# A change to a kernel

A Trainium2 kernel in raw Bass for eight cores. Each change is traced through the code before it is run; then its result is given, and at the end why.

## The inputs

From the reference program:

~~~python
kernel_name = 'mk_rec_standalone_d1_rec_r8_22a765'
~~~

The reference program's inputs, by name, type and shape, before any split over the cores:

~~~text
r_numeric_feats: float32 [1024, 13]
r_user_input: int32 [1024]
r_item_input: int32 [1024]
r_categorical_feats: int32 [1024, 26]
L0_rec_user_emb: float32 [12500, 64]
L0_rec_item_emb: float32 [12500, 64]
L0_rec_cat_tables: float32 [26, 1250, 64]
L0_rec_num_W: float32 [13, 64]
L0_rec_num_b: float32 [13, 64]
L0_rec_Wc: float32 [4, 2624, 2624]
L0_rec_bc: float32 [4, 2624]
L0_rec_W0: float32 [2624, 1024]
L0_rec_b0: float32 [1024]
L0_rec_Wh: float32 [3, 1024, 1024]
L0_rec_bh: float32 [3, 1024]
L0_rec_Wf: float32 [3648, 1]
L0_rec_bf: float32 [1]
~~~

## The kernel

This version passes the check below.

~~~python
import concourse.bass as bass
from concourse import mybir
from contextlib import ExitStack
P = 128
CORES = 8
BATCH = 1024
EMB, N_NUM, N_CAT, VOCAB, N_ROWS = 64, 13, 26, 1250, 12500
D = (2 + N_NUM + N_CAT) * EMB
MLP = 1024
NF = N_CAT + 2
FULL = D // P
HALF = D - FULL * P
HT = MLP // P
NUM0, CAT0 = 2 * EMB, (2 + N_NUM) * EMB
NUM_TILES = (CAT0 - NUM0 + P - 1) // P
L3_COLS = D + 2
SLOT = 2640
RAW, HEADS = 7, 4
BANK = 512
BLOCK = 32
FW_ROWS = P - 2
DENSE_BANK, TURN_BANK = 6, 7
CROSS = [438, 438, 436, 438, 438, 436]
CROSS_L3 = [438, 438, 438, 438, 438, 436]
N_CROSS = 6
XB = 438
LOOKED_UP = [0] + list(range(CAT0, D, P))
X0_GROUPS = [(0, 4), (4, 8), (8, 12), (12, 14)]
X_GROUPS = [(4 * q, 4 * q + 4) for q in range(5)] + [(20, 21)]
H_GROUPS = [(0, 4), (4, 8)]
N_GATHERS = [8, 8, 8, 4]
class Phase:
    def __init__(self, name, weight, source, chunks, bank0, tiles, col0=0, half=None, spans=(), cuts=None, loads=None):
        self.name, self.weight, self.source, self.chunks, self.bank0 = name, weight, source, chunks, bank0
        self.cols, self.col0, self.tiles, self.half = sum(chunks), col0, tiles, half
        self.at = [sum(chunks[:c]) for c in range(len(chunks) + 1)]
        self.n_tiles, self.n_chunks = len(tiles), len(chunks)
        self.spans = [(0, len(chunks))] * (len(tiles) - len(spans)) + list(spans)
        self.first_closing = len(tiles) - max(1, len(spans))
        self.cuts, self.loads = cuts or {}, loads or {}
    def closes(self, t):
        return t >= self.first_closing
    def width(self, t):
        if t == self.half:
            return self.at[self.n_chunks // 2]
        c0, c1 = self.spans[t]
        return self.at[c1] - self.at[c0]
    def pieces(self, t):
        n, w = len(self.tiles[t]), self.width(t)
        if n > 1 and t in self.cuts:
            return [(j * w, (j + 1) * w) for j in range(n)]
        if t in self.cuts:
            ends = [self.at[c] for c in self.cuts[t]]
            return list(zip([0] + ends[:-1], ends))
        return [(0, n * w)]
    def transfers(self, t):
        return self.pieces(t) if t in self.loads else [(0, len(self.tiles[t]) * self.width(t))]
def singles(rows, first=0):
    return [[(row, first + k)] for k, row in enumerate(rows)]
NUM_ROWS = list(range(NUM0, CAT0, P))
ALL_ROWS, H_ROWS = list(range(0, D, P)), list(range(0, MLP, P))
NUM_ORDER = singles(NUM_ROWS[:5]) + [[(NUM_ROWS[6], 6)], [(NUM_ROWS[5], 5)]]
X_ORDER = singles(ALL_ROWS[:19]) + [[(ALL_ROWS[20], 20)], [(ALL_ROWS[19], 19)]]
UP = singles(LOOKED_UP)
UP_FIVES = [[s for (s,) in UP[a:b]] for a, b in ((0, 5), (5, 10), (10, 14))]
H_FOURS = [[s for (s,) in singles(H_ROWS)[a:b]] for a, b in H_GROUPS]
NUM_PAIRS = [[(NUM_ROWS[k], k), (NUM_ROWS[k + 1], k + 1)] for k in (0, 2, 4)]
L3_LAST = [s for (s,) in UP[-3:]]
L3_SPANS = [(0, 2), (2, 4), (4, 5), (5, 6)]
TWOS = [2, 4, 6]
PHASES = [
    Phase("NM", ("w0", 0), "num", [BANK, BANK], DENSE_BANK, NUM_PAIRS[:2] + [[(NUM_ROWS[6], 6)], NUM_PAIRS[2]], half=2),
    Phase("N0", ("wc", 0), "num", CROSS, 0, NUM_ORDER, half=5, cuts={6: TWOS}),
    Phase("L0", ("wc", 0), "x0", CROSS, 0, UP, cuts={13: TWOS}),
    Phase("Ma", ("w0", 0), "x0", [BANK], DENSE_BANK, UP_FIVES),
    Phase("Mb", ("w0", 0), "x0", [BANK], DENSE_BANK, UP_FIVES, col0=BANK),
    Phase("L1", ("wc", 1), "x1", CROSS, 0, X_ORDER, half=19, cuts={20: TWOS}),
    Phase("H0a", ("wh", 0), "h0", [BANK], DENSE_BANK, H_FOURS),
    Phase("H0b", ("wh", 0), "h0", [BANK], DENSE_BANK, H_FOURS, col0=BANK),
    Phase("L2", ("wc", 2), "x2", CROSS, 0, X_ORDER, half=19, cuts={20: TWOS}),
    Phase("H1a", ("wh", 1), "h1", [BANK], DENSE_BANK, H_FOURS),
    Phase("H1b", ("wh", 1), "h1", [BANK], DENSE_BANK, H_FOURS, col0=BANK),
    Phase("N3", ("w3t", 0), "num", CROSS_L3, 0, NUM_ORDER, half=5, cuts={6: TWOS}),
    Phase("H2a", ("wh", 2), "h2", [BANK], DENSE_BANK, H_FOURS),
    Phase("H2b", ("wh", 2), "h2", [BANK], DENSE_BANK, H_FOURS, col0=BANK),
    Phase("L3", ("w3t", 0), "y", CROSS_L3, 0, UP[:-3] + [L3_LAST] * 4, spans=L3_SPANS,
          cuts={10: TWOS, 11: 0, 12: 0, 13: 0, 14: 0}, loads={11, 12, 13, 14})]
PH = {ph.name: ph for ph in PHASES}
INSIDE = {("L1", 7): "Mb", ("L2", 7): "H0b", ("N3", 2): "H1b", ("L3", 3): "H2b"}
ORDER = ["N0", "NM", "L0", "Ma", "L1", "H0a", "L2", "H1a", "N3", "H2a", "L3"]
TILES = []
for _name in ORDER:
    for _t in range(PH[_name].n_tiles):
        if (_name, _t) in INSIDE:
            TILES += [(PH[INSIDE[(_name, _t)]], _k) for _k in range(PH[INSIDE[(_name, _t)]].n_tiles)]
        TILES.append((PH[_name], _t))
PIECES_BEFORE, PE_BEFORE, AT_STREAM = [0], [0], [0]
for _ph, _t in TILES:
    PIECES_BEFORE.append(PIECES_BEFORE[-1] + len(_ph.pieces(_t)))
    PE_BEFORE.append(PE_BEFORE[-1] + (_ph.spans[_t][1] - _ph.spans[_t][0] if _ph.closes(_t) else 1))
    AT_STREAM.append(AT_STREAM[-1] + P * len(_ph.tiles[_t]) * _ph.width(_t))
IN_LOADS = [i for i, (_ph, _t) in enumerate(TILES) if len(_ph.transfers(_t)) > 1]
BIAS_ROW0, _row = {}, 0
for _name, _n in (("M", 8), ("L0", 21), ("L3", 21), ("L1", 21), ("L2", 21), ("H", 24), ("wf", 8)):
    BIAS_ROW0[_name] = _row
    _row += _n
N_BIAS_ROWS = _row
L1_AT, L2_AT, H_AT = 0, 32, 64
N_HB = 8
HB = {"H0a": 0, "H0b": 1, "H1a": 2, "H1b": 3, "H2a": 4, "H2b": 5, "wf": 6}
TURNS = {("N0", 6): [("x0", 0)], ("L0", 2): [("x0", 1)], ("L0", 5): [("x0", 2)], ("L0", 8): [("x0", 3)],
         ("Ma", 2): [("x1", 0)], ("L1", 1): [("x1", 1)], ("L1", 3): [("x1", 2)], ("L1", 5): [("x1", 3)],
         ("Mb", 0): [("x1", 4)], ("L1", 8): [("x1", 5)], ("L1", 10): [("h0", 0)], ("L1", 12): [("h0", 1)],
         ("L2", 0): [("x2", 0)], ("L2", 2): [("x2", 1)], ("L2", 4): [("x2", 2)], ("L2", 6): [("x2", 3)],
         ("H0b", 0): [("x2", 4)], ("L2", 8): [("x2", 5)], ("L2", 11): [("h1", 0)], ("L2", 13): [("h1", 1)],
         ("N3", 3): [("h2", 0)], ("N3", 5): [("h2", 1)]}
PLACES = [(ph.name, t) for ph, t in TILES]
def later(at, n):
    return PLACES[PLACES.index(at) + n]
SPLIT_AFTER = {("N0", 6): 1, ("Ma", 2): 1, ("L1", 1): 1, ("L2", 0): 0, ("L2", 2): 1}
SPLITS = {later(at, SPLIT_AFTER.get(at, 2)): groups for at, groups in TURNS.items()}
SPLITS.update({("L1", 15): [("y", 0)], ("L1", 17): [("y", 1)], ("L1", 19): [("y", 2)], ("L2", 9): [("y", 3)]})
IN_TURN = [g for ph, t in TILES for g in TURNS.get((ph.name, t), [])]
X_OUT = {("Ma", 2): "L0", ("L2", 0): "L1", ("N3", 0): "L2"}
X_DONE = {"L0": 0, "L1": N_CROSS, "L2": 2 * N_CROSS}
RELU_OUT = {("L1", 1): "Ma", ("L1", 8): "Mb", ("L2", 1): "H0a", ("L2", 8): "H0b", ("H1b", 0): "H1a", ("N3", 3): "H1b"}
RELU_NO = {"Ma": 1, "Mb": 2, "H0a": 3, "H0b": 4, "H1a": 5, "H1b": 6}
BANK_AFTER = {"Mb": 1, "H1b": 5, "H2a": 6}
LOGIT_OUT = {("L3", 2): [6], ("L3", 6): [7], ("L3", 14): [0, 1]}
LOGIT_AT_END = [2, 3, 4, 5]
FW_HEADS = {("NM", 1): "N0", ("L0", 1): "NM", ("H2a", 1): "N3"}
FW_RESTS = {("NM", 2): "N0", ("L0", 1): "NM", ("H2a", 1): "N3"}
FW_NO = {"N0": 0, "NM": 6, "N3": 8}
LATE_RESTS, AFTER_LATE_RESTS = ("H2a", 1), ("L3", 0)
NUM_PE, NUM_OUT = ("N0", 1), ("N0", 3)
BIAS_HEADS, BIAS_RESTS, V_SPLIT = ("N0", 0), ("N0", 0), ("N0", 2)
SCALE_F = ("L2", 16)
SPREAD_PE = {("L2", 12): 0, ("L2", 15): 1}
SPREAD_OUT = {("L2", 14): 0, ("L2", 17): 1}
ONES_X = ("N3", 1)
SP_BIAS_OUT, SP_FW_BIAS, SP_ROWS, SP_L3_BIAS = 12, 18, 20, 86
SMALL_AT, _col = {}, 0
for _name, _n in (("idx", NF), ("idx_c", 3 * NF), ("f", NUM_TILES * BLOCK), ("bias", P), ("ident", P), ("v", P),
                  ("marks", N_HB), ("wfc", len(LOOKED_UP)), ("f_wf", NUM_TILES)):
    SMALL_AT[_name] = (_col, _col + _n)
    _col += _n
SMALL_COLS = _col
def groups_of(kind):
    return X0_GROUPS if kind in ("x0", "y") else H_GROUPS if kind[0] == "h" else X_GROUPS
def group_holding(kind, pos):
    return [q for q, (a, b) in enumerate(groups_of(kind)) if a <= pos < b][0]
def chunk_reaching(pos):
    return [c for c in range(N_CROSS) if sum(CROSS[:c + 1]) >= min((pos + 1) * P, D)][0] + 1
def pe_after(i):
    return PE_BEFORE[i + 1]
def chunk_done(name, c):
    for i, (ph, t) in enumerate(TILES):
        if ph.name == name and ph.closes(t) and ph.spans[t][0] <= c < ph.spans[t][1]:
            return PE_BEFORE[i] + c - ph.spans[t][0] + 1
def build(nc, stream, table, small_in, fold, out):
    f32, f32r, i32 = mybir.dt.float32, mybir.dt.float32r, mybir.dt.int32
    ALU, ACT = mybir.AluOpType, mybir.ActivationFunctionType
    bias_dram = nc.dram_tensor("bias_parts", (2, N_BIAS_ROWS * P), f32, kind="Internal").ap()
    n_up = len(LOOKED_UP)
    with ExitStack() as ctx:
        def sb(name, shape, dt=f32):
            return ctx.enter_context(nc.sbuf_tensor(name, shape, dt))
        def sem(name):
            return ctx.enter_context(nc.semaphore(name))
        raw = sb("raw", [P, RAW, SLOT])
        w_lo = nc.alloc_sbuf_tensor_at("w_lo", [P, RAW, SLOT], f32r, offset=nc.sbuf_base - RAW * SLOT * 4)
        w_hi = sb("w_hi", [P, HEADS, SLOT], f32r)
        x0, x = sb("x0", [P, D]), sb("x", [P, D + HALF])
        h = sb("h", [P, MLP])
        st_hi = {"x0": sb("x0T_hi", [P, n_up, P], f32r), "x": sb("xT_hi", [P, FULL + 1, P], f32r),
                 "h": sb("hT_hi", [P, HT, P], f32r)}
        st_lo = {"x0": sb("x0T_lo", [P, n_up, P], f32r), "x": sb("xT_lo", [P, FULL + 1, P], f32r),
                 "h": sb("hT_lo", [P, HT, P], f32r)}
        small = sb("small", [P, SMALL_COLS])
        def part_of(name):
            return small[:, SMALL_AT[name][0]:SMALL_AT[name][1]]
        f_raw = part_of("f").rearrange("p (t c) -> p t c", c=BLOCK)
        f_blocks = sb("f_blocks", [P, NUM_TILES, 4, BLOCK], f32r)
        f_wf, v_raw, v = part_of("f_wf"), part_of("v"), sb("v", [P, P], f32r)
        fw_dense = st_hi["h"][:].rearrange("p t c -> p (t c)")
        fw_cross = st_hi["x"][:].rearrange("p t c -> p (t c)")
        wfh = sb("wfh", [P, MLP])
        y_tmp = wfh[:, 0:BANK]
        wfc, ident = part_of("wfc"), part_of("ident")
        num_fold, feat = h[0:N_NUM + 1, 0:N_NUM * EMB], h[0:N_NUM + 1, N_NUM * EMB:N_NUM * EMB + P]
        bias, bias_hi, bias_lo = part_of("bias"), sb("bias_hi", [P, P], f32r), sb("bias_lo", [P, P], f32r)
        rows = sb("rows", [P, BANK], f32r)
        marks, sel = part_of("marks"), sb("sel", [P, N_HB, P], f32r)
        idx, idx_ok = part_of("idx").bitcast(i32), sb("idx_ok", [P, NF], i32)
        idx_c, idx_f = part_of("idx_c").rearrange("p (k n) -> p k n", k=3), sb("idx_f", [P, 3, NF])
        part, res = sb("part", [P, 8]), sb("res", [1, P])
        one, warm = sb("one", [1, 1]), sb("warm", [1, 1])
        ps = ctx.enter_context(nc.psum_tensor("ps", [P, 8, BANK], f32))
        s_small, s_fold, s_idx_ok = sem("s_small"), sem("s_fold"), sem("s_idx_ok")
        s_f_hi, s_f, s_f_scaled = sem("s_f_hi"), sem("s_f"), sem("s_f_scaled")
        s_v_hi, s_v = sem("s_v_hi"), sem("s_v")
        s_bias_split, s_bias_out = sem("s_bias_split"), sem("s_bias_out")
        s_fw_bias, s_l3_bias, s_rows = sem("s_fw_bias"), sem("s_l3_bias"), sem("s_rows")
        s_sel, s_one = sem("s_sel"), sem("s_one")
        s_spread, s_wfh = sem("s_spread"), sem("s_wfh")
        s_num_mm, s_num = sem("s_num_mm"), sem("s_num")
        s_gather = [sem(f"s_gather{q}") for q in range(len(N_GATHERS))]
        s_raw = [sem(f"s_raw{r}") for r in range(RAW)]
        s_load = {(i, n): sem(f"s_load{i}_{n}") for i in IN_LOADS
                  for n in range(len(TILES[i][0].transfers(TILES[i][1])))}
        s_hi, s_lo, s_pe = sem("s_hi"), sem("s_lo"), sem("s_pe")
        kinds = ("x0", "x1", "h0", "x2", "h1", "h2")
        s_turned = {k: sem(f"s_turned_{k}") for k in kinds}
        s_head = {k: sem(f"s_head_{k}") for k in kinds + ("y",)}
        s_rest = {k: sem(f"s_rest_{k}") for k in kinds + ("y",)}
        s_fw_hi, s_fw = sem("s_fw_hi"), sem("s_fw")
        s_x, s_relu = sem("s_x"), sem("s_relu")
        s_y_sum, s_y = sem("s_y_sum"), sem("s_y")
        s_part, s_logit, s_res, s_stored = sem("s_part"), sem("s_logit"), sem("s_res"), sem("s_stored")
        s_chain = sem("s_chain")
        block = ctx.enter_context(nc.Block())
        def slot(buf, i, a, b, where=slice(0, P)):
            return buf[where, i % buf.shape[1], a:b]
        def loaded(i, piece):
            if i in IN_LOADS:
                return s_load[(i, piece)], 16
            return s_raw[i % RAW], 16 * len([j for j in range(i % RAW, i + 1, RAW) if j not in IN_LOADS])
        def stationary(kind):
            return "x0" if kind in ("x0", "y") else kind[0]
        @block.sync
        def _(sp):
            sp.dma_start(small[:], small_in).then_inc(s_small, 16)
            for i, (ph, t) in enumerate(TILES):
                if i == SP_BIAS_OUT:
                    sp.wait_ge(s_bias_split, 2)
                    for part_no, b in enumerate((bias_hi, bias_lo)):
                        sp.dma_start(bias_dram[part_no].rearrange("(p c) -> p c", c=P),
                                     b[0:N_BIAS_ROWS].bitcast(f32)).then_inc(s_bias_out, 16)
                if i == SP_FW_BIAS:
                    sp.wait_ge(s_bias_out, 32)
                    for name, fw, n in (("M", fw_dense, MLP), ("L0", fw_cross, D)):
                        r0 = BIAS_ROW0[name] * P
                        sp.dma_start(fw[FW_ROWS:P, 0:n].bitcast(f32), bias_dram[:, r0:r0 + n]).then_inc(s_fw_bias, 16)
                if i == SP_ROWS:
                    for name, p0, n, w in (("L1", L1_AT, N_CROSS, XB), ("L2", L2_AT, N_CROSS, XB), ("H", H_AT, N_HB, BANK)):
                        r0 = BIAS_ROW0[name] * P
                        for part_no in range(2):
                            sp.dma_start(rows[p0 + part_no * n:p0 + (part_no + 1) * n, 0:w].bitcast(f32),
                                         bias_dram[part_no, r0:r0 + n * w].rearrange("(c k) -> c k", k=w)
                                         ).then_inc(s_rows, 16)
                if i >= RAW:
                    sp.wait_ge(s_pe, pe_after(i - RAW))
                if i == SP_L3_BIAS:
                    r0 = BIAS_ROW0["L3"] * P
                    sp.dma_start(fw_cross[FW_ROWS:P, 0:L3_COLS].bitcast(f32), bias_dram[:, r0:r0 + L3_COLS]
                                 ).then_inc(s_l3_bias, 16)
                for n, (a, b) in enumerate(ph.transfers(t)):
                    src = stream[AT_STREAM[i] + P * a:AT_STREAM[i] + P * b].rearrange("(p c) -> p c", p=P)
                    sp.dma_start(slot(raw, i, a, b), src).then_inc(loaded(i, n)[0], 16)
            sp.wait_ge(s_res, 1)
            sp.dma_start(out.rearrange("p c -> c p"), res[:]).then_inc(s_stored, 16)
            sp.wait_ge(s_stored, 16)
        @block.gpsimd
        def _(pool):
            pool.wait_ge(s_idx_ok, 1)
            def gather(q, j, at):
                nc.gpsimd.indirect_dma_start(
                    out=x0[:, at:at + EMB], out_offset=None, in_=table,
                    in_offset=bass.IndirectOffsetOnAxis(ap=idx_ok[:, j:j + 1], axis=0)).then_inc(s_gather[q], 16)
            gather(0, N_CAT, 0)
            gather(0, N_CAT + 1, EMB)
            for j in range(N_CAT):
                gather((j + 2) // 8, j, CAT0 + j * EMB)
            pool.wait_ge(s_relu, RELU_NO["Mb"])
            for q, (a, b) in enumerate(X0_GROUPS):
                if q > 0:
                    pool.wait_ge(s_rest["y"], q)
                heads, rests = (s["x0"][:, a:b, :].rearrange("p t c -> p (t c)") for s in (st_hi, st_lo))
                nc.gpsimd.tensor_tensor(y_tmp[:, 0:(b - a) * P], heads, rests, ALU.add).then_inc(s_y_sum, 1)
        def fw_chunk(name, c):
            ph = PH[name]
            return ps[:, ph.bank0 + c, 0:ph.chunks[c]], (fw_dense if name == "NM" else fw_cross)[:, ph.at[c]:ph.at[c + 1]]
        @block.scalar
        def _(act):
            def f_heads():
                for b in (0, 2, 3):
                    ins = nc.scalar.copy(f_blocks[:, :, b, :], f_raw)
                ins.then_inc(s_f_hi, 1)
            def split_heads(kind, q):
                a, b = groups_of(kind)[q]
                if kind == "y":
                    z = y_tmp[:, 0:(b - a) * P]
                    act.wait_ge(s_y_sum, q + 1)
                    for j in range(b - a):
                        tile = z[:, j * P:(j + 1) * P]
                        ins = nc.scalar.activation(tile, tile, ACT.Copy, scale=wfc[:, a + j:a + j + 1])
                    ins.then_inc(s_y, 1)
                    act.wait_ge(s_y, q + 1)
                else:
                    z = ps[:, TURN_BANK, 0:(b - a) * P]
                    act.wait_ge(s_turned[kind], q + 1)
                nc.scalar.copy(st_hi[stationary(kind)][:, a:b, :].rearrange("p t c -> p (t c)"), z).then_inc(s_head[kind], 1)
            act.dma_start(h[0:N_NUM + 1, 0:N_NUM * EMB + P], fold).then_inc(s_fold, 16)
            act.wait_ge(s_one, 1)
            nc.scalar.activation(warm[:], one[:], ACT.Sigmoid)
            act.wait_ge(s_small, 16)
            f_heads()
            for i, (ph, t) in enumerate(TILES):
                at = (ph.name, t)
                if at == BIAS_HEADS:
                    nc.scalar.copy(bias_hi[0:N_BIAS_ROWS], bias[0:N_BIAS_ROWS]).then_inc(s_bias_split, 1)
                if at == V_SPLIT:
                    nc.scalar.copy(v[:], v_raw).then_inc(s_v_hi, 1)
                if at == NUM_OUT:
                    act.wait_ge(s_num_mm, 2)
                    nc.scalar.copy(x0[:, NUM0:NUM0 + 416], ps[:, DENSE_BANK, 0:416]).then_inc(s_num, 1)
                if at in FW_HEADS:
                    for c in range(PH[FW_HEADS[at]].n_chunks):
                        z, kept = fw_chunk(FW_HEADS[at], c)
                        act.wait_ge(s_pe, chunk_done(FW_HEADS[at], c))
                        nc.scalar.copy(kept[0:FW_ROWS], z[0:FW_ROWS]).then_inc(s_fw_hi, 1)
                if at in RELU_OUT:
                    name = RELU_OUT[at]
                    col0 = PH[name].col0
                    act.wait_ge(s_pe, chunk_done(name, 0))
                    nc.scalar.activation(h[:, col0:col0 + BANK], ps[:, DENSE_BANK, :], ACT.Relu).then_inc(s_relu, 1)
                for kind, q in SPLITS.get(at, []):
                    split_heads(kind, q)
                if at == SCALE_F:
                    act.wait_ge(s_f_scaled, 1)
                    f_heads()
                if at in SPREAD_OUT:
                    c = SPREAD_OUT[at]
                    act.wait_ge(s_rest["y"], len(X0_GROUPS))
                    act.wait_ge(s_spread, c + 1)
                    nc.scalar.copy(wfh[:, c * BANK:(c + 1) * BANK], ps[:, DENSE_BANK, :]).then_inc(s_wfh, 1)
                if i >= HEADS:
                    act.wait_ge(s_pe, pe_after(i - HEADS))
                n_loaded = 0
                for n, (a, b) in enumerate(ph.pieces(t)):
                    if n == 0 or i in IN_LOADS:
                        act.wait_ge(*loaded(i, n))
                    nc.scalar.copy(slot(w_hi, i, a, b), slot(raw, i, a, b)).then_inc(s_hi, 1)
            act.wait_ge(s_logit, 1)
            nc.scalar.activation(res[:], ps[0:1, TURN_BANK, 0:P], ACT.Sigmoid).then_inc(s_res, 1)
        @block.vector
        def _(dve):
            n_chain = [0]
            def link(ins):
                n_chain[0] += 1
                ins.then_inc(s_chain, 1)
                dve.wait_ge(s_chain, n_chain[0])
            def f_rests(times):
                dve.wait_ge(s_f_hi, times)
                nc.vector.tensor_tensor(f_blocks[:, :, 1, :], f_raw, f_blocks[:, :, 0, :], ALU.subtract
                                        ).then_inc(s_f, 1)
            def split_rests(kind, q):
                a, b = groups_of(kind)[q]
                z = ps[:, TURN_BANK, 0:(b - a) * P] if kind != "y" else y_tmp[:, 0:(b - a) * P]
                heads, rests = (s[stationary(kind)][:, a:b, :].rearrange("p t c -> p (t c)") for s in (st_hi, st_lo))
                dve.wait_ge(s_head[kind], q + 1)
                nc.vector.tensor_tensor(rests, z, heads, ALU.subtract).then_inc(s_rest[kind], 1)
            def x_read_out(layer, c):
                a, b = PH[layer].at[c], PH[layer].at[c + 1]
                z = ps[:, c, 0:b - a]
                dve.wait_ge(s_pe, chunk_done(layer, c))
                if layer == "L0":
                    dve.wait_ge(s_num, 2)
                if c == N_CROSS - 1 and layer != "L2":
                    nc.vector.scalar_tensor_tensor(x[:, D:D + HALF], z[:, b - a - HALF:], 1.0, x0[:, D - HALF:D],
                                                   ALU.add, ALU.mult)
                nc.vector.scalar_tensor_tensor(x[:, a:b], z, 1.0, x0[:, a:b], ALU.add, ALU.mult).then_inc(s_x, 1)
            def dense_logit(name):
                ph = PH[name]
                w = wfh[:, ph.col0:ph.col0 + BANK]
                k = N_CROSS + ph.col0 // BANK
                dve.wait_ge(s_wfh, 2)
                dve.wait_ge(s_pe, chunk_done(name, 0))
                nc.vector.scalar_tensor_tensor(w, ps[:, DENSE_BANK, :], 0.0, w, ALU.max, ALU.mult,
                                               accum_out=part[:, k:k + 1]).then_inc(s_part, 1)
            def cross_logit(c):
                ph = PH["L3"]
                a, b = ph.at[c], ph.at[c + 1]
                if c == 0:
                    dve.wait_ge(s_x, 3 * N_CROSS)
                dve.wait_ge(s_pe, chunk_done("L3", c))
                nc.vector.scalar_tensor_tensor(x[:, a:b], ps[:, c, 0:b - a], 1.0, x[:, a:b],
                                               ALU.mult, ALU.mult, accum_out=part[:, c:c + 1]).then_inc(s_part, 1)
            nc.vector.memset(one[:], 1.0).then_inc(s_one, 1)
            dve.wait_ge(s_small, 16)
            size, top, base = (idx_c[:, k] for k in range(3))
            n, wrap, at_row = (idx_f[:, k] for k in range(3))
            link(nc.vector.tensor_copy(n, idx))
            link(nc.vector.scalar_tensor_tensor(wrap, n, 0.0, size, ALU.is_lt, ALU.mult))
            link(nc.vector.tensor_tensor(at_row, n, wrap, ALU.add))
            link(nc.vector.scalar_tensor_tensor(n, at_row, 0.0, top, ALU.max, ALU.min))
            nc.vector.tensor_tensor(idx_ok[:], n, base, ALU.add).then_inc(s_idx_ok, 1)
            f_rests(1)
            for i, (ph, t) in enumerate(TILES):
                at = (ph.name, t)
                if at == BIAS_RESTS:
                    dve.wait_ge(s_bias_split, 1)
                    nc.vector.tensor_tensor(bias_lo[0:N_BIAS_ROWS], bias[0:N_BIAS_ROWS], bias_hi[0:N_BIAS_ROWS],
                                            ALU.subtract).then_inc(s_bias_split, 1)
                    nc.vector.tensor_copy(sel[:], marks.unsqueeze(2).to_broadcast([P, N_HB, P])).then_inc(s_sel, 1)
                if at == V_SPLIT:
                    dve.wait_ge(s_v_hi, 1)
                    v_rest = v[3 * BLOCK:FW_ROWS]
                    nc.vector.tensor_tensor(v_rest, v_raw[3 * BLOCK:FW_ROWS], v_rest, ALU.subtract).then_inc(s_v, 1)
                if at == NUM_OUT:
                    dve.wait_ge(s_num_mm, 2)
                    nc.vector.tensor_copy(x0[:, NUM0 + 416:CAT0], ps[:, TURN_BANK, 0:416]).then_inc(s_num, 1)
                if at in FW_RESTS:
                    for c in range(PH[FW_RESTS[at]].n_chunks):
                        z, kept = fw_chunk(FW_RESTS[at], c)
                        block2 = slice(2 * BLOCK, 3 * BLOCK)
                        dve.wait_ge(s_fw_hi, FW_NO[FW_RESTS[at]] + c + 1)
                        nc.vector.tensor_tensor(kept[block2], z[block2], kept[block2], ALU.subtract).then_inc(s_fw, 1)
                if at in X_OUT:
                    for c in range(N_CROSS):
                        x_read_out(X_OUT[at], c)
                for kind, q in SPLITS.get(at, []):
                    split_rests(kind, q)
                if at == SCALE_F:
                    nc.vector.tensor_tensor(f_raw, f_raw, f_wf.unsqueeze(2).to_broadcast(
                        [P, NUM_TILES, BLOCK]), ALU.mult).then_inc(s_f_scaled, 1)
                    f_rests(2)
                if at == ONES_X:
                    nc.vector.memset(x[:, D:L3_COLS], 1.0)
                for c in LOGIT_OUT.get(at, []):
                    if c >= N_CROSS:
                        dense_logit("H2a" if c == N_CROSS else "H2b")
                    else:
                        cross_logit(c)
                for n, (a, b) in enumerate(ph.pieces(t)):
                    dve.wait_ge(s_hi, PIECES_BEFORE[i] + n + 1)
                    nc.vector.tensor_tensor(slot(w_lo, i, a, b), slot(raw, i, a, b), slot(w_hi, i, a, b),
                                            ALU.subtract).then_inc(s_lo, 1)
            for c in LOGIT_AT_END:
                cross_logit(c)
        @block.tensor
        def _(pe):
            def transposes(kind, q):
                a, b = groups_of(kind)[q]
                before = IN_TURN.index((kind, q)) - 1
                if before < 0:
                    pe.wait_ge(s_num, 2)
                    pe.wait_ge(s_small, 16)
                elif (kind, q) == ("x0", 1):
                    pe.wait_ge(s_fw, FW_NO["NM"] + 2)
                else:
                    pe.wait_ge(s_rest[IN_TURN[before][0]], IN_TURN[before][1] + 1)
                if kind == "x0":
                    pe.wait_ge(s_gather[q], 16 * N_GATHERS[q])
                elif kind[0] == "x":
                    pe.wait_ge(s_x, X_DONE["L0" if kind == "x1" else "L1"] + chunk_reaching(b - 1))
                else:
                    pe.wait_ge(s_relu, 2 * int(kind[1]) + q + 1)
                src = {"x0": x0, "x1": x, "x2": x}.get(kind, h)
                for j, pos in enumerate(range(a, b)):
                    col = LOOKED_UP[pos] if kind == "x0" else pos * P
                    mm = nc.tensor.transpose(ps[:, TURN_BANK, j * P:(j + 1) * P], src[:, col:col + P], ident)
                mm.then_inc(s_turned[kind], 1)
            def bias_rows(ph, c, p0, n, mark, start):
                k = slice(p0, p0 + 2 * n)
                w = ph.chunks[c]
                return nc.tensor.matmul(ps[:, ph.bank0 + c, 0:w], sel[k, mark, :], rows[k, 0:w], start=start, stop=False,
                                        skip_group_check=not start)
            def operands(ph):
                if ph.source == "num":
                    return f_blocks[:].rearrange("p t b c -> p t (b c)"), None
                return st_hi[stationary(ph.source)], st_lo[stationary(ph.source)]
            def chunks_of(ph, t):
                if t == ph.half:
                    middle = ph.n_chunks // 2
                    return [c for pair in zip(range(middle), range(middle, ph.n_chunks)) for c in pair]
                return list(range(*ph.spans[t]))
            def slabs_of(ph, t):
                return [(pos, j * ph.width(t) - ph.at[ph.spans[t][0]]) for j, (_, pos) in enumerate(ph.tiles[t])]
            def in_second_half(ph, t, c):
                return t == ph.half and c >= ph.n_chunks // 2
            def product(i, c, st, pos, moving, off, start=False, stop=False):
                ph, t = TILES[i]
                a, n = off + ph.at[c], ph.chunks[c]
                where = slice(0, P)
                if t == ph.half:
                    where = slice(HALF, P) if in_second_half(ph, t, c) else slice(0, HALF)
                    a -= ph.at[ph.n_chunks // 2] if in_second_half(ph, t, c) else 0
                return nc.tensor.matmul(ps[:, ph.bank0 + c, 0:n], st[where, pos, :], moving[where, a:a + n],
                                        start=start, stop=stop, skip_group_check=ph.name in ("L1", "L2"))
            def piece_with(i, c, off):
                ph, t = TILES[i]
                a = off + ph.at[c] - (ph.at[ph.n_chunks // 2] if in_second_half(ph, t, c) else 0)
                return PIECES_BEFORE[i] + 1 + [n for n, (_, b) in enumerate(ph.pieces(t)) if a < b][0]
            def rest_products(i):
                ph, t = TILES[i]
                hi = operands(ph)[0]
                slabs = slabs_of(ph, t)
                for j, (pos, off) in enumerate(slabs):
                    for c in chunks_of(ph, t):
                        pe.wait_ge(s_lo, piece_with(i, c, off))
                        mm = product(i, c, hi, pos, w_lo[:, i % RAW], off, stop=ph.closes(t) and j == len(slabs) - 1)
                mm.then_inc(s_pe, 1)
            for i, (ph, t) in enumerate(TILES):
                at = (ph.name, t)
                if at == NUM_PE:
                    pe.wait_ge(s_fold, 16)
                    for c in range(2):
                        nc.tensor.matmul(ps[:, DENSE_BANK + c, 0:416], feat, num_fold[:, c * 416:(c + 1) * 416],
                                         start=True, stop=True).then_inc(s_num_mm, 1)
                for kind, q in TURNS.get(at, []):
                    transposes(kind, q)
                if at in SPREAD_PE:
                    c = SPREAD_PE[at]
                    pe.wait_ge(s_relu, RELU_NO["H0b"])
                    if c > 0:
                        pe.wait_ge(s_wfh, c)
                    k = slice(H_AT, H_AT + 2 * N_HB)
                    nc.tensor.matmul(ps[:, DENSE_BANK, :], sel[k, HB["wf"] + c, :], rows[k], start=True, stop=True
                                     ).then_inc(s_spread, 1)
                num = ph.source == "num"
                hi, lo = operands(ph)
                heads = w_hi[:, i % HEADS]
                opens = t == 0
                chunks, slabs = chunks_of(ph, t), slabs_of(ph, t)
                first = opens
                if opens and ph.name in ("L1", "L2"):
                    pe.wait_ge(s_sel, 1)
                    pe.wait_ge(s_rows, 96)
                    for c in range(N_CROSS):
                        pe.wait_ge(s_x, X_DONE["L0" if ph.name == "L1" else "L1"] + c + 1)
                        bias_rows(ph, c, L1_AT if ph.name == "L1" else L2_AT, N_CROSS, c, False)
                    first = False
                if opens and ph.source[0] == "h":
                    pe.wait_ge(s_sel, 1)
                    pe.wait_ge(s_rows, 96)
                    if ph.name == "H0a":
                        pe.wait_ge(s_relu, RELU_NO["Mb"])
                    elif ph.name == "H0b":
                        pe.wait_ge(s_relu, RELU_NO["H0a"])
                    elif ph.name == "H1a":
                        pe.wait_ge(s_wfh, 2)
                    elif ph.name == "H2b":
                        pe.wait_ge(s_part, 1)
                    else:
                        pe.wait_ge(s_relu, BANK_AFTER[ph.name])
                    bias_rows(ph, 0, H_AT, N_HB, HB[ph.name], True)
                    first = False
                if opens and ph.name == "NM":
                    pe.wait_ge(s_num, 2)
                    pe.wait_ge(s_rest["x0"], 1)
                if opens and ph.name in ("Ma", "Mb"):
                    pe.wait_ge(s_v, 1)
                    pe.wait_ge(s_fw_bias, 32)
                    if ph.name == "Ma":
                        pe.wait_ge(s_fw, FW_NO["NM"] + 2)
                    if ph.name == "Mb":
                        pe.wait_ge(s_relu, BANK_AFTER["Mb"])
                    nc.tensor.matmul(ps[:, DENSE_BANK, :], v[:], fw_dense[:, ph.col0:ph.col0 + BANK], start=True, stop=False)
                    first = False
                if at == ("L0", ph.n_tiles - 1) or (opens and ph.name == "L3"):
                    pe.wait_ge(s_v, 1)
                    if ph.name == "L0":
                        pe.wait_ge(s_fw_bias, 32)
                    else:
                        pe.wait_ge(s_l3_bias, 16)
                    for c in range(N_CROSS):
                        if ph.name == "L3":
                            pe.wait_ge(s_fw, FW_NO["N3"] + c + 1)
                        nc.tensor.matmul(ps[:, c, 0:ph.chunks[c]], v[:], fw_cross[:, ph.at[c]:ph.at[c + 1]],
                                         start=ph.name == "L3", stop=False)
                    first = False
                if num:
                    pe.wait_ge(s_f, 2 if ph.name == "N3" else 1)
                else:
                    pe.wait_ge(s_rest[ph.source], max(group_holding(ph.source, pos) for pos, _ in slabs) + 1)
                if ph.closes(t) and ph.n_chunks > 1:
                    steps = [(c, j) for c in chunks for j in range(len(slabs))]
                    if ph.spans[t] != (0, ph.n_chunks):
                        steps = [(c, j) for j in range(len(slabs)) for c in chunks]
                    for c, j in steps:
                        pos, off = slabs[j]
                        pe.wait_ge(s_lo, piece_with(i, c, off))
                        product(i, c, hi, pos, heads, off)
                        if lo is not None:
                            product(i, c, lo, pos, heads, off)
                        mm = product(i, c, hi, pos, w_lo[:, i % RAW], off, stop=(j == len(slabs) - 1))
                        if j == len(slabs) - 1:
                            mm.then_inc(s_pe, 1)
                    continue
                for j, (pos, off) in enumerate(slabs):
                    for c in chunks:
                        pe.wait_ge(s_hi, piece_with(i, c, off))
                        if first and j == 0 and ph.name == "L0":
                            pe.wait_ge(s_fw, FW_NO["N0"] + c + 1)
                        if first and j == 0 and ph.name == "N3":
                            pe.wait_ge(s_x, X_DONE["L2"] + c + 1)
                        product(i, c, hi, pos, heads, off, start=(first and j == 0))
                    if lo is not None:
                        for c in chunks:
                            product(i, c, lo, pos, heads, off)
                if at == AFTER_LATE_RESTS:
                    rest_products(i - 1)
                if at != LATE_RESTS:
                    rest_products(i)
            for k in list(range(N_CROSS, 8)) + list(range(N_CROSS)):
                pe.wait_ge(s_part, k - N_CROSS + 1 if k >= N_CROSS else k + 3)
                mm = nc.tensor.matmul(ps[0:1, TURN_BANK, 0:P], part[:, k:k + 1], ident, start=(k == N_CROSS),
                                      stop=(k == N_CROSS - 1))
            mm.then_inc(s_logit, 1)
def kernel(**inputs):
    import numpy as np
    import concourse.bacc as bacc
    from concourse.bass_utils import run_bass_kernel_spmd as run
    v = {k.replace("L0_rec_", "").replace("r_", "", 1) if k.startswith("r_") else k.replace("L0_rec_", ""):
         np.asarray(a) for k, a in inputs.items()}
    f4 = np.float32
    wf = v["Wf"][:, 0]
    w3t = np.zeros((1, D, L3_COLS), f4)
    w3t[0, :, :D] = v["Wc"][3].T
    w3t[0, :, D] = v["bc"][3]
    weights = {"wc": v["Wc"], "w0": v["W0"][None], "wh": v["Wh"], "w3t": w3t}
    blocks = []
    for ph, t in TILES:
        w = weights[ph.weight[0]][ph.weight[1]]
        c0, c1 = ph.spans[t]
        if t == ph.half:
            row = ph.tiles[t][0][0]
            split = ph.at[ph.n_chunks // 2]
            tile = np.zeros((P, split), f4)
            tile[:HALF] = w[row:row + HALF, ph.col0:ph.col0 + split]
            tile[HALF:, :ph.cols - split] = w[row:row + HALF, ph.col0 + split:ph.col0 + ph.cols]
        else:
            tile = np.concatenate([w[row:row + P, ph.col0 + ph.at[c0]:ph.col0 + ph.at[c1]] for row, _ in ph.tiles[t]],
                                  axis=1)
        blocks += [tile[:, a:b].reshape(-1) for a, b in ph.transfers(t)]
    stream = np.concatenate(blocks)
    bias = np.zeros((N_BIAS_ROWS, P), f4)
    def place(name, b, shift=0):
        at = BIAS_ROW0[name] * P + shift
        bias.reshape(-1)[at:at + b.size] = b
    place("M", v["b0"])
    place("L0", v["bc"][0])
    place("L3", np.concatenate([wf[:D], v["bf"]]))
    at = PH["L1"].at
    for name, k in (("L1", 1), ("L2", 2)):
        for c in range(N_CROSS):
            place(name, v["bc"][k][at[c]:at[c + 1]], c * XB)
    place("H", v["bh"].reshape(-1))
    place("wf", wf[D:])
    marks = np.zeros((P, N_HB), f4)
    for p0, n in ((L1_AT, N_CROSS), (L2_AT, N_CROSS), (H_AT, N_HB)):
        for k in range(2 * n):
            marks[p0 + k, k % n] = 1
    fold = np.zeros((N_NUM + 1, N_NUM * EMB), f4)
    for j in range(N_NUM):
        fold[j, j * EMB:(j + 1) * EMB] = v["num_W"][j]
    fold[N_NUM] = v["num_b"].reshape(-1)
    feats = np.concatenate([v["numeric_feats"].T, np.ones((1, BATCH), f4)])
    v_in = np.zeros((4, BLOCK, BATCH), f4)
    v_in[:, :N_NUM + 1] = feats
    v_in = v_in.reshape(P, BATCH)
    v_in[FW_ROWS:] = 1
    n_rows = N_NUM * EMB
    f_in, f_scale = np.zeros((NUM_TILES * P, BLOCK), f4), np.ones(NUM_TILES * P, f4)
    for j in range(N_NUM):
        f_in[j * EMB:(j + 1) * EMB, j] = v["num_W"][j]
    f_in[:n_rows, N_NUM] = v["num_b"].reshape(-1)
    f_scale[:n_rows] = wf[NUM0:CAT0]
    f_in[n_rows:], f_scale[n_rows:] = f_in[n_rows - HALF:n_rows], f_scale[n_rows - HALF:n_rows]
    f_in = f_in.reshape(NUM_TILES, P, BLOCK).transpose(1, 0, 2).reshape(P, NUM_TILES * BLOCK)
    f_scale = f_scale.reshape(NUM_TILES, P).T
    idx = np.concatenate([v["categorical_feats"], v["user_input"][:, None], v["item_input"][:, None]], axis=1)
    size = np.array([VOCAB] * N_CAT + [N_ROWS] * 2, f4)
    base = np.array([VOCAB * j for j in range(N_CAT)] + [N_CAT * VOCAB, N_CAT * VOCAB + N_ROWS], f4)
    idx_cst = np.ascontiguousarray(np.broadcast_to(np.stack([size, size - 1, base]), (P, 3, NF)))
    table = np.concatenate([v["cat_tables"].reshape(-1, EMB), v["user_emb"], v["item_emb"]])
    wf_col = np.stack([wf[r:r + P] for r in LOOKED_UP], axis=1)
    bias_cols = np.zeros((P, P), f4)
    bias_cols[:N_BIAS_ROWS] = bias
    fixed = {"idx_c": idx_cst.reshape(P, 3 * NF), "f": f_in, "bias": bias_cols, "ident": np.eye(P, dtype=f4),
             "marks": marks, "wfc": wf_col, "f_wf": f_scale}
    maps = []
    for core in range(CORES):
        mine = slice(core * P, (core + 1) * P)
        small = np.zeros((P, SMALL_COLS), f4)
        own = {"idx": np.ascontiguousarray(idx[mine].astype(np.int32)).view(f4), "v": v_in[:, mine]}
        for name, a in {**fixed, **own}.items():
            small[:, SMALL_AT[name][0]:SMALL_AT[name][1]] = a
        maps.append({"stream": stream, "table": np.ascontiguousarray(table), "small_in": small,
                     "fold": np.concatenate([fold, feats[:, mine]], axis=1)})
    nc = bacc.Bacc("TRN2", target_bir_lowering=False, num_devices=CORES)
    aps = [nc.dram_tensor(k, a.shape, mybir.dt.from_np(a.dtype), kind="ExternalInput").ap()
           for k, a in maps[0].items()]
    o = nc.dram_tensor("prob", (P, 1), mybir.dt.float32, kind="ExternalOutput").ap()
    build(nc, *aps, o)
    r = run(nc, maps, core_ids=list(range(CORES)))
    return np.concatenate([r.results[core]["prob"] for core in range(CORES)], axis=0)
~~~

## The check

Each version is built for the chip and then run in the instruction-level simulator with its race detector on. The run must end, and the outputs must be finite and agree with the reference within bounds. A version can fail by a data race, a semaphore race, a deadlock, NaN or inf, wrong values, a read of memory that it has not written, or a refusal by the build. The simulator fills memory that was never written with NaN and refuses most reads of bytes that still belong to an earlier tile. The race detector takes semaphore waits and drains, with what follows from them, as order. Queue order serves between TensorE's matmuls and transposes, except in the row-tile case below; on another engine it does not order a compute instruction's write after an earlier compute instruction's read, whatever the distance. It also counts as data races, when nothing orders them, two engines on one PSUM bank and 32-partition quadrant, reads included; two matmuls from different row tiles of one tiling mode into one bank and quadrant; and two Pool instructions in which different Q7 cores both read or both write the same 16 partitions, the cores being counted from each operand's start partition. A wait on an engine's compute instruction covers its earlier compute instructions. Most reads of SBUF or PSUM bytes last written under another tensor's name are refused, padding included.

## Change 1, to the kernel above

~~~diff
--- before.py
+++ after.py
@@ -15,7 +15,8 @@
 NUM_TILES = (CAT0 - NUM0 + P - 1) // P
 L3_COLS = D + 2
 SLOT = 2640
-RAW, HEADS = 7, 4
+HEADS, ROW, RING = 4, 2048, 9 * 2048
+N_SEMS = 24
 BANK = 512
 BLOCK = 32
 FW_ROWS = P - 2
@@ -53,8 +54,6 @@
             ends = [self.at[c] for c in self.cuts[t]]
             return list(zip([0] + ends[:-1], ends))
         return [(0, n * w)]
-    def transfers(self, t):
-        return self.pieces(t) if t in self.loads else [(0, len(self.tiles[t]) * self.width(t))]
 def singles(rows, first=0):
     return [[(row, first + k)] for k, row in enumerate(rows)]
 NUM_ROWS = list(range(NUM0, CAT0, P))
@@ -94,12 +93,40 @@
         if (_name, _t) in INSIDE:
             TILES += [(PH[INSIDE[(_name, _t)]], _k) for _k in range(PH[INSIDE[(_name, _t)]].n_tiles)]
         TILES.append((PH[_name], _t))
-PIECES_BEFORE, PE_BEFORE, AT_STREAM = [0], [0], [0]
+PIECES_BEFORE, PE_BEFORE, START, ROUNDS = [0], [0], [], [[]]
+_at = 0
 for _ph, _t in TILES:
     PIECES_BEFORE.append(PIECES_BEFORE[-1] + len(_ph.pieces(_t)))
     PE_BEFORE.append(PE_BEFORE[-1] + (_ph.spans[_t][1] - _ph.spans[_t][0] if _ph.closes(_t) else 1))
-    AT_STREAM.append(AT_STREAM[-1] + P * len(_ph.tiles[_t]) * _ph.width(_t))
-IN_LOADS = [i for i, (_ph, _t) in enumerate(TILES) if len(_ph.transfers(_t)) > 1]
+    _size = len(_ph.tiles[_t]) * _ph.width(_t)
+    if _at + _size > RING:
+        _at = 0
+        ROUNDS.append([])
+    START.append(_at)
+    ROUNDS[-1].append(len(START) - 1)
+    _at += _size
+def end_of(i):
+    ph, t = TILES[i]
+    return START[i] + len(ph.tiles[t]) * ph.width(t)
+TRANSFERS = []
+for _r, _tiles in enumerate(ROUNDS):
+    _cuts = {end_of(_tiles[-1])}
+    _free = [i for i in _tiles if not TILES[i][0].loads or TILES[i][1] not in TILES[i][0].loads]
+    _cuts |= set(range(0, end_of(_free[-1]) if _free else 0, ROW))
+    for i in _tiles:
+        if i not in _free:
+            _cuts |= {START[i]} | {START[i] + b for _, b in TILES[i][0].pieces(TILES[i][1])}
+    _ends = sorted(_cuts | {0})
+    TRANSFERS += [(_r, a, b) for a, b in zip(_ends, _ends[1:])]
+def covering(i, a, b):
+    r = [r for r, tiles in enumerate(ROUNDS) if i in tiles][0]
+    return [k for k, (q, c, d) in enumerate(TRANSFERS) if q == r and c < START[i] + b and d > START[i] + a]
+def overwritten(k):
+    r, c, d = TRANSFERS[k]
+    return max((i for tiles in ROUNDS[:r] for i in tiles if START[i] < d and end_of(i) > c), default=None)
+def begins_with(k):
+    r, c, d = TRANSFERS[k]
+    return [i for i in ROUNDS[r] if c <= START[i] < d]
 BIAS_ROW0, _row = {}, 0
 for _name, _n in (("M", 8), ("L0", 21), ("L3", 21), ("L1", 21), ("L2", 21), ("H", 24), ("wf", 8)):
     BIAS_ROW0[_name] = _row
@@ -167,8 +194,8 @@
             return ctx.enter_context(nc.sbuf_tensor(name, shape, dt))
         def sem(name):
             return ctx.enter_context(nc.semaphore(name))
-        raw = sb("raw", [P, RAW, SLOT])
-        w_lo = nc.alloc_sbuf_tensor_at("w_lo", [P, RAW, SLOT], f32r, offset=nc.sbuf_base - RAW * SLOT * 4)
+        raw = sb("raw", [P, RING])
+        w_lo = nc.alloc_sbuf_tensor_at("w_lo", [P, RING], f32r, offset=nc.sbuf_base - RING * 4)
         w_hi = sb("w_hi", [P, HEADS, SLOT], f32r)
         x0, x = sb("x0", [P, D]), sb("x", [P, D + HALF])
         h = sb("h", [P, MLP])
@@ -205,9 +232,7 @@
         s_spread, s_wfh = sem("s_spread"), sem("s_wfh")
         s_num_mm, s_num = sem("s_num_mm"), sem("s_num")
         s_gather = [sem(f"s_gather{q}") for q in range(len(N_GATHERS))]
-        s_raw = [sem(f"s_raw{r}") for r in range(RAW)]
-        s_load = {(i, n): sem(f"s_load{i}_{n}") for i in IN_LOADS
-                  for n in range(len(TILES[i][0].transfers(TILES[i][1])))}
+        s_raw = [sem(f"s_raw{r}") for r in range(N_SEMS)]
         s_hi, s_lo, s_pe = sem("s_hi"), sem("s_lo"), sem("s_pe")
         kinds = ("x0", "x1", "h0", "x2", "h1", "h2")
         s_turned = {k: sem(f"s_turned_{k}") for k in kinds}
@@ -219,44 +244,44 @@
         s_part, s_logit, s_res, s_stored = sem("s_part"), sem("s_logit"), sem("s_res"), sem("s_stored")
         s_chain = sem("s_chain")
         block = ctx.enter_context(nc.Block())
-        def slot(buf, i, a, b, where=slice(0, P)):
-            return buf[where, i % buf.shape[1], a:b]
-        def loaded(i, piece):
-            if i in IN_LOADS:
-                return s_load[(i, piece)], 16
-            return s_raw[i % RAW], 16 * len([j for j in range(i % RAW, i + 1, RAW) if j not in IN_LOADS])
+        def in_ring(buf, i, a, b):
+            return buf[:, START[i] + a:START[i] + b]
+        def landed(k):
+            return s_raw[k % N_SEMS], 16 * (k // N_SEMS + 1)
         def stationary(kind):
             return "x0" if kind in ("x0", "y") else kind[0]
         @block.sync
         def _(sp):
             sp.dma_start(small[:], small_in).then_inc(s_small, 16)
-            for i, (ph, t) in enumerate(TILES):
-                if i == SP_BIAS_OUT:
+            at_stream = 0
+            for k, (_, c0, c1) in enumerate(TRANSFERS):
+                now = begins_with(k)
+                if SP_BIAS_OUT in now:
                     sp.wait_ge(s_bias_split, 2)
                     for part_no, b in enumerate((bias_hi, bias_lo)):
                         sp.dma_start(bias_dram[part_no].rearrange("(p c) -> p c", c=P),
                                      b[0:N_BIAS_ROWS].bitcast(f32)).then_inc(s_bias_out, 16)
-                if i == SP_FW_BIAS:
+                if SP_FW_BIAS in now:
                     sp.wait_ge(s_bias_out, 32)
                     for name, fw, n in (("M", fw_dense, MLP), ("L0", fw_cross, D)):
                         r0 = BIAS_ROW0[name] * P
                         sp.dma_start(fw[FW_ROWS:P, 0:n].bitcast(f32), bias_dram[:, r0:r0 + n]).then_inc(s_fw_bias, 16)
-                if i == SP_ROWS:
+                if SP_ROWS in now:
                     for name, p0, n, w in (("L1", L1_AT, N_CROSS, XB), ("L2", L2_AT, N_CROSS, XB), ("H", H_AT, N_HB, BANK)):
                         r0 = BIAS_ROW0[name] * P
                         for part_no in range(2):
                             sp.dma_start(rows[p0 + part_no * n:p0 + (part_no + 1) * n, 0:w].bitcast(f32),
                                          bias_dram[part_no, r0:r0 + n * w].rearrange("(c k) -> c k", k=w)
                                          ).then_inc(s_rows, 16)
-                if i >= RAW:
-                    sp.wait_ge(s_pe, pe_after(i - RAW))
-                if i == SP_L3_BIAS:
+                if overwritten(k) is not None:
+                    sp.wait_ge(s_pe, pe_after(overwritten(k)))
+                if SP_L3_BIAS in now:
                     r0 = BIAS_ROW0["L3"] * P
                     sp.dma_start(fw_cross[FW_ROWS:P, 0:L3_COLS].bitcast(f32), bias_dram[:, r0:r0 + L3_COLS]
                                  ).then_inc(s_l3_bias, 16)
-                for n, (a, b) in enumerate(ph.transfers(t)):
-                    src = stream[AT_STREAM[i] + P * a:AT_STREAM[i] + P * b].rearrange("(p c) -> p c", p=P)
-                    sp.dma_start(slot(raw, i, a, b), src).then_inc(loaded(i, n)[0], 16)
+                src = stream[at_stream:at_stream + P * (c1 - c0)].rearrange("(p c) -> p c", p=P)
+                sp.dma_start(raw[:, c0:c1], src).then_inc(landed(k)[0], 16)
+                at_stream += P * (c1 - c0)
             sp.wait_ge(s_res, 1)
             sp.dma_start(out.rearrange("p c -> c p"), res[:]).then_inc(s_stored, 16)
             sp.wait_ge(s_stored, 16)
@@ -336,11 +361,13 @@
                     nc.scalar.copy(wfh[:, c * BANK:(c + 1) * BANK], ps[:, DENSE_BANK, :]).then_inc(s_wfh, 1)
                 if i >= HEADS:
                     act.wait_ge(s_pe, pe_after(i - HEADS))
-                n_loaded = 0
+                waited = -1
                 for n, (a, b) in enumerate(ph.pieces(t)):
-                    if n == 0 or i in IN_LOADS:
-                        act.wait_ge(*loaded(i, n))
-                    nc.scalar.copy(slot(w_hi, i, a, b), slot(raw, i, a, b)).then_inc(s_hi, 1)
+                    for k in covering(i, a, b):
+                        if k > waited:
+                            act.wait_ge(*landed(k))
+                            waited = k
+                    nc.scalar.copy(w_hi[:, i % HEADS, a:b], in_ring(raw, i, a, b)).then_inc(s_hi, 1)
             act.wait_ge(s_logit, 1)
             nc.scalar.activation(res[:], ps[0:1, TURN_BANK, 0:P], ACT.Sigmoid).then_inc(s_res, 1)
         @block.vector
@@ -434,7 +461,7 @@
                         cross_logit(c)
                 for n, (a, b) in enumerate(ph.pieces(t)):
                     dve.wait_ge(s_hi, PIECES_BEFORE[i] + n + 1)
-                    nc.vector.tensor_tensor(slot(w_lo, i, a, b), slot(raw, i, a, b), slot(w_hi, i, a, b),
+                    nc.vector.tensor_tensor(in_ring(w_lo, i, a, b), in_ring(raw, i, a, b), w_hi[:, i % HEADS, a:b],
                                             ALU.subtract).then_inc(s_lo, 1)
             for c in LOGIT_AT_END:
                 cross_logit(c)
@@ -499,7 +526,7 @@
                 for j, (pos, off) in enumerate(slabs):
                     for c in chunks_of(ph, t):
                         pe.wait_ge(s_lo, piece_with(i, c, off))
-                        mm = product(i, c, hi, pos, w_lo[:, i % RAW], off, stop=ph.closes(t) and j == len(slabs) - 1)
+                        mm = product(i, c, hi, pos, in_ring(w_lo, i, 0, end_of(i) - START[i]), off, stop=ph.closes(t) and j == len(slabs) - 1)
                 mm.then_inc(s_pe, 1)
             for i, (ph, t) in enumerate(TILES):
                 at = (ph.name, t)
@@ -584,7 +611,7 @@
                         product(i, c, hi, pos, heads, off)
                         if lo is not None:
                             product(i, c, lo, pos, heads, off)
-                        mm = product(i, c, hi, pos, w_lo[:, i % RAW], off, stop=(j == len(slabs) - 1))
+                        mm = product(i, c, hi, pos, in_ring(w_lo, i, 0, end_of(i) - START[i]), off, stop=(j == len(slabs) - 1))
                         if j == len(slabs) - 1:
                             mm.then_inc(s_pe, 1)
                     continue
@@ -620,7 +647,7 @@
     w3t[0, :, :D] = v["Wc"][3].T
     w3t[0, :, D] = v["bc"][3]
     weights = {"wc": v["Wc"], "w0": v["W0"][None], "wh": v["Wh"], "w3t": w3t}
-    blocks = []
+    laid = []
     for ph, t in TILES:
         w = weights[ph.weight[0]][ph.weight[1]]
         c0, c1 = ph.spans[t]
@@ -633,8 +660,9 @@
         else:
             tile = np.concatenate([w[row:row + P, ph.col0 + ph.at[c0]:ph.col0 + ph.at[c1]] for row, _ in ph.tiles[t]],
                                   axis=1)
-        blocks += [tile[:, a:b].reshape(-1) for a, b in ph.transfers(t)]
-    stream = np.concatenate(blocks)
+        laid.append(tile)
+    rounds = [np.concatenate([laid[i] for i in tiles], axis=1) for tiles in ROUNDS]
+    stream = np.concatenate([rounds[r][:, c0:c1].reshape(-1) for r, c0, c1 in TRANSFERS])
     bias = np.zeros((N_BIAS_ROWS, P), f4)
     def place(name, b, shift=0):
         at = BIAS_ROW0[name] * P + shift
~~~

### Trace

1. Hunks in order.
 - Constants: `RAW` goes; `RING = 18432` columns, `ROW = 2048`, `N_SEMS = 24` come.
 - `transfers` goes.
 - `START`, `ROUNDS`, `TRANSFERS`, `covering`, `overwritten`, `begins_with` replace the slot bookkeeping.
 - `raw`/`w_lo` become `[P, RING]`.
 - `s_raw` has 24 members and `s_load` goes; `in_ring`, `landed` replace `slot`, `loaded`.
 - SP loops over transfers, with the bias DMAs keyed on `begins_with`.
 - ACT waits per covering transfer; DVE and PE index the ring.
 - The host lays the stream out by round and transfer.

2. Space. Old `raw` took 7·2640·4 = 73920 bytes per partition, new takes 18432·4 = 73728. `w_lo` sits at `nc.sbuf_base - RING * 4`, taken right after `raw`, and 73728 is a multiple of 32, so the alias is exact. Semaphores: the old 7 plus 12 (four L3 tiles of three pieces) become 24.

3. Layout by hand. Tile numbers: N0 0–6, NM 7–10, L0 11–24, Ma 25–27, L1 28–34 and 38–51 around Mb 35–37, H0a 52–53, L2 54–60 and 63–76 around H0b 61–62, H1a 77–78, N3 79–80 and 83–87 around H1b 81–82, H2a 88–89, L3 90–92 and 95–106 around H2b 93–94. Round 0 is tiles 0–6, ending at 6·2624+1312 = 17056; tile 7 would reach 19104, so it starts round 1. The rounds begin at tiles 0, 7, 15, 22, 29, 36, 43, 50, 57, 64, 71, 78, 85, 92, 99. Round 14 is 4·2626 = 10504, then 2628+2628+1314+1308, ending at 18382, inside 18432.

4. Transfers cover the data? Round 0 cuts at 0, 2048, …, 16384, 17056: nine transfers without gap. Round 14 has cuts to 10240, then 10504, then 12 piece ends: 18 transfers. The host concatenates `laid` per round and slices the same `TRANSFERS`, while SP advances `at_stream` by `P * (c1 - c0)`. Order and sizes agree, so each tile's bytes land at `START[i]`.

5. ACT reads. For tile 1 (2624–5248), `covering` gives transfers 1 and 2 (2048–4096, 4096–6144); both are waited before the copy. Tile 103's pieces each match one transfer. `waited` restarts per tile, so a shared transfer is waited again by the next tile, which matters for semaphore reuse below.

6. Could a DMA overwrite bytes still in use? `overwritten(k)` takes the greatest tile of any earlier round that overlaps. Round 1, 0–2048 gives tile 0; round 2, 16384–18368 gives tile 14; round 14, 17946–18382 finds tile 70 of round 9, but SP already waited for tile 98 on the piece ending at 17074. `pe_after` counts increments on matmuls, which the Trainium skill's tensor engine page states complete in program order. PE's products waited on `s_lo`, which followed ACT's and DVE's reads, so raw and `w_lo` users are done.

7. Within a round: a transfer straddles two tiles. Can DVE write `w_lo` of tile i while the straddling DMA is still writing? ACT waits for every transfer overlapping the piece, and DVE waits `s_hi` for it. Later transfers start beyond those bytes. Names also hold: DVE reads DMA-written `raw` and replaces exactly that tile's bytes under `w_lo`; the next tile's head stays `raw`.

8. Semaphore race: transfer k+24 uses transfer k's semaphore at `16 * (k // N_SEMS + 1)`. The DMA page warns that two in-flight DMAs sharing a semaphore can satisfy one another's wait. Rounds hold 9 transfers (8 in rounds 7 and 12), so k lies two or three rounds back. A transfer of round r is issued after a PE wait on a tile of round r−1, so everything in round r−2 is consumed. The dense last round: local transfer 17 goes back to round 13's local transfer 2 (4096–6144, tiles 93–94); SP has waited for tile 98 by then. The first 24 use distinct semaphores. ACT's last wait on k therefore precedes increment k+24.

9. Deadlock: the new lookahead varies. ACT waits `pe_after(i - HEADS)`, so any PE wait at tile j that the old order could satisfy needs ACT position at most j+4, hence data of tiles up to j+3. The distance from a tile to the latest tile its transfers await: tile 15 awaits 8; 22 awaits 16; 43 awaits 37; 57 (to column 4096) awaits 52, START 3936; 58 awaits 53; 61 awaits 56; 92 awaits 87; 103 awaits 97. The minimum is 5, so tile j+3 awaits at most j−2, already done.

10. The delayed rests: tile 89's products come in tile 90. Does tile 90's load await 89? Its columns 10662–13288 use transfers to 14336, which await tile 84. Tile 95 is the first to await 89, after both. No cycle.

11. Bias DMAs. Tile 12 starts at 9280, tile 18 at 7872, tile 20 at 13120. Before tile 18's the SP waits reach only tile 10, and `s_fw_bias` is first needed at tile 24. `s_rows` is needed at tile 28, issued after waits up to tile 12. `SP_L3_BIAS`: does it overwrite `xT_hi` rows while L2 reads them? Tile 86 starts at 2626 in round 12; transfer 2048–4096 overlaps tile 79 (2048–4674), so the wait is `pe_after(79)`, past L2's last tile 76, and before the bias DMA in code order.

12. Operand legality. `in_ring` gives a 2-D access over 128 partitions; half tiles slice rows 0–63 and 64–127 as earlier. All starts are even element counts and fp32-aligned. A moving read stays within one tile, at most 438 or 512 columns. `w_hi` keeps width 2640, above 2628. No removed name (`slot`, `RAW`, `IN_LOADS`, `AT_STREAM`) is still used.

13. Weighing: the riskiest new access is the straddling DMA into ring bytes of earlier rounds; `sp.wait_ge(s_pe, pe_after(overwritten(k)))` closes it, and the reuse of 24 semaphores follows from the same wait. No fault is left standing, so the forecast is that the version passes.

Verdict before the run: it passes the check (chance of passing: 90 in 100).

### Result

The version passed the check. It also gave the right result on a Trainium2 chip.

## Why change 1 passed

A near version failed with a semaphore race:

~~~text
SemaphoreRace: SP (I-339) increments semaphore 135:s_raw12 from 128 to 144 and is not ordered after Activation (I-985)'s wait for it >= 128, which can be met by SP (I-307) (incremented it to 128) and also by this update: on hardware the wait may pass after either.
~~~

From that version to this one:

~~~diff
--- before.py
+++ after.py
@@ -17,5 +17,5 @@
 SLOT = 2640
 HEADS, ROW, RING = 4, 2048, 9 * 2048
-N_SEMS = 16
+N_SEMS = 24
 BANK = 512
 BLOCK = 32
~~~

The riskiest place is semaphore reuse: `landed(k)` returns `s_raw[k % N_SEMS]` at `16 * (k // N_SEMS + 1)`, so the increment of transfer k + `N_SEMS` must be ordered after ACT's wait for transfer k or after the increments which that wait counted. No wait in the kernel checks this directly. Only `sp.wait_ge(s_pe, pe_after(overwritten(k)))` orders the two, through PE's products of an older tile.

Recounted, rounds 0 to 13 hold 9 transfers each, 8 in rounds 7 and 12; round 14, which is cut into L3's pieces, holds 18 (124 to 141). With 16 semaphores, transfer 140 reuses `s_raw12` of transfer 124, the first of the same round. The message's values fit: 128 is 16·8 for transfer 124, and 144 is 16·9 for transfer 140. By then SP has waited only up to tile 98, while ACT's wait for 124 belongs to tile 99, and none of SP's waits shows that transfer 124 has landed. Hence the reported race between I-339 and I-985.

`N_SEMS = 24` takes transfers 139 to 141 back to 115 to 117, which hold tiles 92 to 94, already consumed when tile 98 is done. Earlier transfers reach at least two rounds back.

The rule is the message's: a wait must not be meetable by an increment that it did not count and that is ordered neither after the wait nor after the increments it counted. The Trainium skill's DMA page likewise warns against two DMAs in flight on one semaphore. Harm by the near version on a chip was not run.

The trace in hindsight. Step 8 decided it: it found the shared semaphores, singled out the 18-transfer last round, and traced local transfer 17 (141) back to 117, behind the wait for tile 98.

Step 11 is false in one count: "issued after waits up to tile 12". Before the transfer 12288–14336, which holds tile 20's start, comes 10240–12288, and that overlaps tile 13 of round 1 (11904–14528), so the waits reach tile 13. Tile 28 still comes far later, so its conclusion stands.

The round starts, the transfer counts and step 9's minimum distance of 5 hold on recounting. The pass bears out the `raw`/`w_lo` alias of step 2 and the absence of a deadlock.

To carry over. When DMA transfers share a rotating set of semaphores, find the part of the schedule with the most transfers per ring pass, and check there that transfer k + N is issued after the wait for transfer k or after the increments which that wait counted.
